# A change to a kernel

A Trainium2 kernel in raw Bass. Each change is traced through the code before it is run; then its result is given, and at the end why.

## The inputs

The reference program's inputs, by name, type and shape:

~~~text
x: float32 [3125, 128]
src: int32 [100000]
dst: int32 [100000]
edge_type_8: int32 [100000]
edge_weight1: float32 [100000, 1]
L0_gnn_W1l: float32 [128, 128]
L0_gnn_b1: float32 [128]
L0_gnn_W1r: float32 [128, 128]
L0_gnn_W2l: float32 [128, 128]
L0_gnn_b2: float32 [128]
L0_gnn_W2r: float32 [128, 128]
L1_gnn_q_w0: float32 [128, 128]
L1_gnn_q_b0: float32 [128]
L1_gnn_k_w0: float32 [128, 128]
L1_gnn_k_b0: float32 [128]
L1_gnn_v_w0: float32 [128, 128]
L1_gnn_v_b0: float32 [128]
L1_gnn_s_w0: float32 [128, 128]
L1_gnn_s_b0: float32 [128]
L1_gnn_q_w1: float32 [128, 128]
L1_gnn_q_b1: float32 [128]
L1_gnn_k_w1: float32 [128, 128]
L1_gnn_k_b1: float32 [128]
L1_gnn_v_w1: float32 [128, 128]
L1_gnn_v_b1: float32 [128]
L1_gnn_s_w1: float32 [128, 128]
L1_gnn_s_b1: float32 [128]
L2_gnn_Wq: float32 [128, 128]
L2_gnn_bq: float32 [128]
L2_gnn_Wk: float32 [128, 128]
L2_gnn_bk: float32 [128]
L2_gnn_Wv: float32 [128, 128]
L2_gnn_bv: float32 [128]
L2_gnn_Wo: float32 [128, 128]
L2_gnn_bo: float32 [128]
L2_gnn_edge_bias: float32 [8, 8]
L2_gnn_W1: float32 [128, 128]
L2_gnn_b1: float32 [128]
L2_gnn_W2: float32 [128, 128]
L2_gnn_b2: float32 [128]
L2_gnn_g1: float32 [128]
L2_gnn_be1: float32 [128]
L2_gnn_g2: float32 [128]
L2_gnn_be2: float32 [128]
L3_gnn_W1: float32 [128, 128]
L3_gnn_b1: float32 [128]
L3_gnn_W2: float32 [128, 128]
L3_gnn_b2: float32 [128]
~~~

## The kernel

This version passes the check below. Parts that the changes do not touch are left out, as marked.

~~~python
from contextlib import ExitStack
import concourse.bass as bass
from concourse import mybir
F32 = mybir.dt.float32
BF16 = mybir.dt.bfloat16
F8 = mybir.dt.float8e4
I32 = mybir.dt.int32
U8 = mybir.dt.uint8
ALU = mybir.AluOpType
ACT = mybir.ActivationFunctionType
AX = mybir.AxisListType
P = 128
N = 3125
E = 100000
D = 128
HEADS = 8
CH = D // HEADS
# ... lines 18 to 23 left out
GROUP = 7
RING = 4
LOOPS = 28
PER_WINDOW = 2
SPAN = PER_WINDOW * GROUP
GROUPS = RING * LOOPS
WINDOWS = RING // PER_WINDOW
STEPS = GROUP * GROUPS
# ... lines 32 to 36 left out
AW = D + 2 * HEADS
# ... lines 38 to 46 left out
SCALE = CH ** -0.5
# ... lines 48 to 94 left out
def gnn_kernel(nc, A):
# ... lines 96 to 102 left out
    with ctx:
        def sb(name, shape, dt=F32):
            return ctx.enter_context(nc.sbuf_tensor(name, shape, dt))
        def sem(name):
            return ctx.enter_context(nc.semaphore(name))
# ... lines 108 to 131 left out
        out_att = outs[:, :].rearrange("p (s j w) -> p s j w", s=RING, j=GROUP)
        work = sb("work", [P, 7760])
# ... lines 134 to 140 left out
        bias = sb("bias", [P, STEPS, HEADS])
# ... lines 142 to 144 left out
        ebias = sb("ebias", [P, TYPES, HEADS])
# ... lines 146 to 167 left out
        before = sb("before", [P, 1], I32)
# ... lines 169 to 173 left out
        tails = sb("tails", [P, 3, D])
# ... lines 175 to 177 left out
        head_w = sb("head_w", [P, 3, HEADS])
# ... lines 179 to 182 left out
        last_i = sb("last_i", [P, NB], I32)
        bn_st = sb("bn_st", [P, NB, 6])
        mean_var = sb("mean_var", [P, NB, 2])
        var = sb("var", [P, NB])
        root = sb("root", [P, NB])
        rinv = sb("rinv", [P, NB])
        rden = sb("rden", [P, NB, HEADS])
        fences = sb("fences", [P, RING, HEADS, GROUP + 1])
        UA = sb("UA", [P, RING, 2, HEADS, GROUP + 1])
        MS = sb("MS", [P, RING, HEADS, GROUP + 1])
        LS = sb("LS", [P, RING, HEADS, GROUP + 1])
        DE = sb("DE", [P, 2, 2, HEADS, GROUP])
        LD = sb("LD", [P, 2, HEADS, GROUP + 1])
        last_rows = arena[0:NP, 0:NB * AW]
        kvq = arena[0:NP, NB * AW:NB * AW + QBUF * PER_BANK * 3 * D].rearrange(
            "p (s i f) -> p s i f", s=QBUF, f=3 * D)
        T1 = outs[:, 0:NB * D].rearrange("p (i f) -> p i f", f=D)
        aT = work[:, 0:NODES]
        T2 = work[:, NB * D:2 * NB * D].rearrange("p (i f) -> p i f", f=D)
        KN = KEEP[:, :].rearrange("p (i f) -> p i f", f=D)
        def node_rows(k):
            w = AW if KINDS[k] == ATT else D
            return last_rows[:, 0:NB * w].rearrange("p (i f) -> p i f", f=w)
        SEVERAL = 4 * GROUP
        dstf, bound, rank, column_no, later, equal = (work[:, i * STEPS:(i + 1) * STEPS] for i in range(6))
        rank_i = bound.bitcast(I32)
        column_no_i = later.bitcast(I32)
        part_less_i = rank[:, 0:P].bitcast(I32)
        below = arena[:, 0:SEVERAL * STEPS // 4].bitcast(U8).rearrange("p (a t) -> p a t", a=SEVERAL)
        other_i = arena[:, 7 * STEPS:8 * STEPS].bitcast(I32)
        other = arena[:, 8 * STEPS:9 * STEPS]
        edges_back = arena[:, 0:4 * STEPS].bitcast(I32).rearrange("p (t c) -> p t c", c=4)
        MORE_AT = NB * P + STEPS + GROUP * TYPES * (1 + HEADS)
        bias_flat = bias[:, :, :].rearrange("p t h -> p (t h)")
        brow = bias_flat[0:1, NB * P:NB * P + 17 * D].rearrange("p (i f) -> p i f", f=D)
        LOW_AT = NB * P + STEPS
        brow_low = work[0:1, LOW_AT:LOW_AT + LINEAR * D].bitcast(BF16).rearrange("p (a i f) -> p a i f", a=2, f=D)
        brow_rest = work[0:1, LOW_AT + LINEAR * D:LOW_AT + 2 * LINEAR * D].rearrange("p (i f) -> p i f", f=D)
# ... lines 221 to 228 stand in the diff
        type_i = work[:, 6 * STEPS:7 * STEPS].bitcast(I32)
        hot_ty = work[:, NB * P + STEPS:NB * P + STEPS + GROUP * TYPES].rearrange("p (j k) -> p j k", k=TYPES)
        bias_k = work[:, NB * P + STEPS + GROUP * TYPES:MORE_AT].rearrange(
            "p (j h k) -> p j h k", k=TYPES, h=HEADS)
        left = {k: (bias_flat if k == 0 else work)[0:NP, 0:NB * D].rearrange("p (i f) -> p i f", f=D)
                for k in PICKS}
        HOT = NB * P // 2
        made_at = {0: [(bias_flat, 0), (bias_flat, HOT), (work, 2 * STEPS), (work, LOW_AT + 17 * D)],
                   1: [None] * RING + [(work, MORE_AT), (work, MORE_AT + HOT)]}
        hot_made = {k: [at and at[0][0:NP, at[1]:at[1] + HOT].bitcast(BF16).rearrange("p (i e) -> p i e", e=P)
                        for at in made_at[k]] for k in made_at}
        KEPT_AT = NB * P // 4
        kept_flat = [work[:, u * KEPT_AT:(u + 1) * KEPT_AT].bitcast(F8) for u in range(KEPT)]
        hot_kept = [a.rearrange("p (i e) -> p i e", e=P) for a in kept_flat]
        pick_at = [arena[:, PICK_AT + u * (NP + P // 2):] for u in range(RING)]
        pick_src = [a[:, 0:NP] for a in pick_at]
        pick_tile = [a[0:NP, NP:NP + P // 2].bitcast(BF16) for a in pick_at]
        def by_edge(a):
            return a.rearrange("p (f t) -> p t f", t=GROUP + 1)[:, 1:GROUP + 1, :]
        def column(a, t):
            return a.rearrange("p (f t) -> p f t", t=GROUP + 1)[:, :, t]
        banks_ps = ctx.enter_context(nc.psum_tensor("banks_ps", [P, 4 * 512], F32))
        bank = [banks_ps[:, b * 512:(b + 1) * 512] for b in range(4)]
        pair_ps = ctx.enter_context(nc.psum_tensor("pair_ps", [P, 2 * 512], F32))
        hist_ps, flag_ps = pair_ps[:, 0:512], pair_ps[:, 512:1024]
        iota_ps = flag_ps[:, 384:384 + LO]
# ... lines 255 to 261 stand in the diff
        pick_bank = [b[:, 0:3 * D].rearrange("p (a f) -> p a f", a=3)
                     for b in (bank[1], bank[2], bank[3], cin_ps, cout_ps, hist_ps)]
        source_bank = [bank[0][0:NP, u * P:(u + 1) * P] for u in range(RING)]
        s_x = [sem(f"x_loaded{b}") for b in range(NBLK)]
        s_spare = sem("spare_rows_filled")
        s_edges = sem("edges_loaded")
        s_weights = sem("weights_loaded")
        s_parts = sem("bias_parts_laid")
        s_const = sem("constants_made")
        s_zero = sem("constants_cleared")
        s_before = sem("before_loaded")
        s_flagT = sem("flags_transposed")
        s_vec = sem("vec_done")
        s_pe = sem("pe_jobs")
        s_act = sem("act_jobs")
        s_evict = sem("projections_taken")
        s_brows = sem("bias_rows_stored")
        s_brow = sem("bias_rows_spread")
        s_root = sem("roots_taken")
        s_norm = sem("norm_scaled")
        s_table = sem("tables_stored")
        s_idx = sem("indices_staged")
        s_land = [sem(f"rows_landed{s}") for s in range(RING)]
        s_window = [sem(f"windows_landed{s}") for s in range(WINDOWS)]
        s_query = sem("edge_queries_landed")
        s_laid = sem("queries_laid")
        s_order = sem("order_checked")
        s_spilled = sem("unsorted_stored")
        s_other = sem("other_edges_loaded")
        s_rank = sem("rank_steps")
        s_row = sem("ranked_rows_laid")
        s_placed = sem("ranked_rows_stored")
        s_back = sem("sorted_edges_loaded")
        s_far = sem("far_windows_summed")
        s_col = sem("pick_sources_laid")
        s_across = sem("pick_sources_turned")
        s_tile = sem("pick_tiles_numbered")
        s_onehot = sem("pick_onehots_made")
        s_small = sem("pick_onehots_narrowed")
# ... lines 301 to 304 left out
        s_on = sem("carried_on")
        s_store = [sem(f"rows_stored{s}") for s in range(RING)]
        s_agg = sem("agg_steps")
        s_att = sem("att_steps")
        s_weigh = sem("weights_exped")
        s_rows = sem("att_rows_laid")
# ... lines 311 to 356 left out
        for k in range(PASSES):
            agg_base[k], att_base[k], land_base[k], weigh_base[k] = a, t, list(l), w
            idx_base[k] = x
            x += idx_per[KINDS[k]] * GROUPS
            for s in range(RING):
                l[s] += 16 * (GROUP * LOOPS - (LOOPS - 1) * picks(k, s))
            if KINDS[k] == ATT:
                t += (A_STEPS[k] + B_STEPS) * GROUPS
                w += 3 * GROUPS
            else:
                a += STEPS
        rows_base = weigh_base
        def store_base(k):
            return 16 * LOOPS * k
        def after_a(k, g, i):
            first = A_STEPS[k] * g + B_STEPS * (g - 1)
            if isinstance(g, int) and g == 0:
                first = 0
            return first + att_base[k] + i
        def after_b(k, g, i):
            na = GROUPS if isinstance(g, int) and g == GROUPS - 1 else g + 2
# ... lines 378 to 406 left out
        def slot_out(k, s):
            return (out_att if KINDS[k] == ATT else out_plain)[:, s, :, :]
        block = ctx.enter_context(nc.Block())
        @block.vector
        def _(v):
            done = [0]
            def step(ins, mark=None):
                done[0] += 1
                ins.then_inc(s_vec, 1)
                v.wait_ge(s_vec, done[0])
                if mark:
                    MARK[mark] = done[0]
            def ready(semaphore, value):
                if not (isinstance(value, int) and value == 0):
# ... lines 421 to 423 left out
            def spread(a, b, last=D):
                b0, b1 = BLOCKS[b]
                return a[0:NP, b0:b1].unsqueeze(2).to_broadcast([NP, b1 - b0, last])
# ... lines 427 to 447 left out
            def mapped(name, src, dst, b, row, more, mark=None):
                for i in range(*BLOCKS[b]):
                    ins = v.scalar_tensor_tensor(src[0:NP, i, :], src[0:NP, i, :], mean_var[0:NP, i, 0:1],
                                                 affine[0:NP, row, :], ALU.subtract, ALU.mult)
                step(ins)
                inverse_root(name, b)
                for i in range(*BLOCKS[b]):
                    ins = v.scalar_tensor_tensor(dst[0:NP, i, :], src[0:NP, i, :], rinv[0:NP, i:i + 1], more(i),
                                                 ALU.mult, ALU.add)
                step(ins, mark)
            RANK_FIRST, RANK_EACH = 5, 2 + 3 * (STEPS // SEVERAL)
            def rank_edges():
# ... lines 460 to 466 left out
                counted(v.memset(row4[:, :], 0), 5)
                with v.Fori(0, P) as j:
                    at = j * RANK_EACH + RANK_FIRST
                    v.wait_ge(s_other, j * 16 + 16)
                    counted(v.tensor_copy(other, other_i), at + 1)
                    counted(v.tensor_scalar(bound, dstf, sort_half[:, bass.ds(j, 1)], None, ALU.add), at + 2)
                    v.nop(nofuse=True)
                    wide = [P, SEVERAL, STEPS]
                    with v.Fori(0, STEPS // SEVERAL) as a:
                        mine = bass.ds(a * SEVERAL, SEVERAL)
                        n = at + a * 3 + 2
                        counted(v.tensor_tensor(below, bound[:, mine].unsqueeze(2).to_broadcast(wide),
                                                other.unsqueeze(1).to_broadcast(wide), ALU.is_gt), n + 1)
                        counted(v.tensor_reduce(sort_below[:, :], below, AX.X, ALU.add), n + 2)
                        counted(v.tensor_tensor(rank[:, mine], rank[:, mine], sort_below[:, :], ALU.add), n + 3)
                first = RANK_FIRST + P * RANK_EACH
                with v.Fori(0, STEPS) as t:
                    n = t * 3 + first
                    one = bass.ds(t, 1)
                    counted(v.tensor_scalar(later, column_no, column_no[:, one], None, ALU.is_gt), n + 1)
                    counted(v.scalar_tensor_tensor(equal, dstf, dstf[:, one], later, ALU.is_equal, ALU.mult), n + 2)
                    counted(v.tensor_tensor(rank, rank, equal, ALU.add), n + 3)
                first += 3 * STEPS
                counted(v.tensor_copy(rank_i, rank), first + 1)
                def row_of(t):
                    one = bass.ds(t, 1)
                    v.tensor_copy(row4[:, 0:1], src_i[:, one])
                    v.tensor_copy(row4[:, 1:2], dst_i[:, one])
                    v.tensor_copy(row4[:, 2:3], type_i[:, one])
                    v.tensor_copy(rank_one[:, :], rank_i[:, one]).then_inc(s_row, 1)
                row_of(0)
                with v.Fori(1, STEPS) as t:
                    v.wait_ge(s_placed, t * 16)
                    row_of(t)
                v.wait_ge(s_back, 32)
                v.tensor_copy(src_i[:, :], edges_back[:, :, 0])
                v.tensor_copy(dst_i[:, :], edges_back[:, :, 1])
                counted(v.tensor_copy(type_i[:, :], edges_back[:, :, 2]), first + 2)
# ... lines 505 to 510 stand in the diff
                    if b == 0:
                        v.wait_ge(s_spare, 16)
                    v.wait_ge(s_x[b], 32)
                    moments("h0", XR, b)
                    rectified(XR, H, b)
                elif stage == 1:
                    inverse_root("h0", b)
            v.wait_ge(s_const, 5)
            v.wait_ge(s_edges, 16 * 9)
            v.wait_ge(s_before, 32)
            step(v.tensor_copy(dstf, dst_i[:, :]))
            step(v.tensor_copy(small[:, 0:1], before[:, :]))
            step(v.tensor_tensor(equal[:, 0:1], dstf[:, 0:1], small[:, 0:1], ALU.is_lt))
            step(v.tensor_tensor(equal[:, 1:STEPS], dstf[:, 1:STEPS], dstf[:, 0:STEPS - 1], ALU.is_lt))
            step(v.memset(carT[:, 1, :], 1.0))
            step(v.tensor_reduce(small[:, 9:10], equal, AX.X, ALU.max), "disorder")
            v.wait_ge(s_order, 1)
            step(v.tensor_scalar(unsorted_i[:, :], flag_ps[:, 301:302], 0.0, None, ALU.is_gt), "order")
            unsorted = v.value_load(unsorted_i[0:1, 0:1], min_val=0, max_val=1)
            with v.If(unsorted > 0):
                rank_edges()
            step(v.tensor_copy(dstf, dst_i[:, :]), "ordered")
            step(v.memset(out_plain[:, RING - 1, GROUP - 1, :], 0.0))
            step(v.memset(window, 0.0))
            step(v.memset(zero_bf[:, :], 0.0))
            step(v.memset(same[:, 0:1], 0.0))
            step(v.tensor_tensor(same[:, 1:STEPS], dstf[:, 1:STEPS], dstf[:, 0:STEPS - 1], ALU.is_equal))
            step(v.tensor_scalar(fence[:, :], same[:, :], -1.0, -NEG, ALU.add, ALU.mult))
            step(v.tensor_copy(small[:, 0:1], before[:, :]))
            step(v.tensor_tensor(small[:, 1:2], dstf[:, 0:1], small[:, 0:1], ALU.is_equal))
            step(v.tensor_tensor(small[:, 2:3], dstf[:, 0:1], dstf[:, STEPS - 1:STEPS], ALU.is_equal))
            step(v.tensor_tensor(small[:, 3:4], small[:, 1:2], small[:, 2:3], ALU.mult))
            step(v.tensor_copy(tails[:, 1, :], small[:, 1:2].to_broadcast([P, P])))
            step(v.tensor_copy(tails[:, 0, :], small[:, 3:4].to_broadcast([P, P])), "whole")
            step(v.tensor_tensor(typef, dstf, dstf[:, 0:1].to_broadcast([P, STEPS]), ALU.is_equal))
            step(v.tensor_reduce(small[:, 7:8], typef, AX.X, ALU.add))
            step(v.tensor_copy(small[:, 8:9], part_i[:, :]))
            step(v.tensor_copy(tile_base[:, :], first_i[:, :]))
# ... lines 549 to 554 left out
            ahead = work[:, 5 * STEPS:6 * STEPS].rearrange("p (g j) -> p g j", j=SPAN)
            step(v.tensor_tensor(ahead, by_window, by_window[:, :, 0:1].to_broadcast([P, STEPS // SPAN, SPAN]),
# ... lines 557 to 563 left out
            def plain_group(k, it, s):
# ... lines 565 to 567 left out
                picked = units(k, s) if not (isinstance(it, int) and it == 0) else []
# ... lines 569 to 572 left out
                ops = (ALU.mult, ALU.add) if KINDS[k] == SUM else (ALU.add, ALU.max)
# ... lines 574 to 590 left out
            def one_hot(k, it, s, piece):
# ... lines 592 to 597 left out
                ins = v.tensor_tensor(hot_made[k][u][:, t0:t1, :],
                                      pick_tile[u % RING].unsqueeze(1).to_broadcast([NP, PIECE, P]),
# ... lines 600 to 607 left out
            def take_apart(k):
# ... lines 609 to 613 left out
                step(v.tensor_copy(tile_no, lo_iota[0:NP, 1:NB + 1].unsqueeze(2).to_broadcast([NP, NB, P])))
# ... lines 615 to 620 left out
            def hots(it, s, part):
# ... lines 622 to 626 left out
                v.tensor_tensor(hot[:, b, :, :],
                                lohi[:, part, bass.ds(first, GROUP)].unsqueeze(2).to_broadcast([P, GROUP, width]),
                                iota_ps[:, 0:width].unsqueeze(1).to_broadcast([P, GROUP, width]),
                                ALU.is_equal).then_inc(s_hot, 1)
            def edge_bias(it, s, part):
# ... lines 632 to 634 left out
                if part == 0:
                    v.tensor_tensor(hot_ty[:, :, :],
                                    typef[:, bass.ds(first, GROUP)].unsqueeze(2).to_broadcast([P, GROUP, TYPES]),
                                    iota_ps[:, 0:TYPES].unsqueeze(1).to_broadcast([P, GROUP, TYPES]),
                                    ALU.is_equal).then_inc(s_bias, 1)
                elif part == 1:
                    v.tensor_tensor(bias_k,
                                    hot_ty.unsqueeze(2).to_broadcast([P, GROUP, HEADS, TYPES]),
                                    ebias_ps.unsqueeze(1).to_broadcast([P, GROUP, HEADS, TYPES]),
                                    ALU.mult).then_inc(s_bias, 1)
                else:
                    v.tensor_reduce(bias[:, bass.ds(first, GROUP), :], bias_k, AX.X, ALU.add).then_inc(s_bias, 1)
            def part_a(k, it, s, g):
                b = s % 2
                n = 0
                def chain(ins):
                    nonlocal n
                    n += 1
                    ins.then_inc(s_att, 1)
                    v.wait_ge(s_att, after_a(k, g, n))
                first = it * (RING * GROUP) + s * GROUP
                wide = [P, GROUP, D]
                v.wait_ge(s_laid, g + (att_number(k) * GROUPS + 1))
                v.nop(nofuse=True)
                chain(v.copy_predicated(prod, near_late[:, s, :].unsqueeze(2).to_broadcast(wide),
                                        next_q.unsqueeze(1).to_broadcast(wide)))
                v.wait_ge(s_land[s], landed(k, it, s))
                chain(v.tensor_tensor(prod, prod, ring[:, s, :, 0:D], ALU.mult))
                scores = UA[:, s, 1, :, 1:GROUP + 1].rearrange("p h j -> p j h")
                chain(v.tensor_reduce(scores, prod.rearrange("p j (h c) -> p j h c", c=CH), AX.X, ALU.add))
                if k == 4:
                    chain(v.tensor_tensor(scores, scores, bias[:, bass.ds(first, GROUP), :], ALU.add))
                v.wait_ge(s_idx, g * 4 + (idx_base[k] + 4))
                chain(v.tensor_tensor_scan(flat(MS[:, s, :, :]), flat(fences[:, s, :, :]),
                                           flat(UA[:, s, 1, :, :]), 0.0, ALU.add, ALU.max))
                chain(v.tensor_tensor(UA[:, s, 0, :, 1:GROUP + 1], MS[:, s, :, 0:GROUP],
                                      fences[:, s, :, 1:GROUP + 1], ALU.add))
                chain(v.tensor_tensor(DE[:, b, :, :, :], UA[:, s, :, :, 1:GROUP + 1],
                                      MS[:, s, :, 1:GROUP + 1].unsqueeze(1).to_broadcast([P, 2, HEADS, GROUP]),
                                      ALU.subtract))
                assert n == A_STEPS[k]
            def flat(a):
                return a.rearrange("p h t -> p (h t)")
            def part_b(k, it, s, g):
                b = s % 2
                n = 0
                def chain(ins):
                    nonlocal n
                    n += 1
                    ins.then_inc(s_att, 1)
                    v.wait_ge(s_att, after_b(k, g, n))
                v.wait_ge(s_weigh, g * 3 + (weigh_base[k] + 3))
                v.wait_ge(s_on, g + (att_number(k) * GROUPS + 1))
                chain(v.tensor_tensor_scan(flat(LS[:, s, :, :]), flat(LD[:, b, :, :]), flat(LA[b][:, :, :]),
                                           0.0, ALU.mult, ALU.add))
# ... lines 690 to 700 stand in the diff
                turned = cin_ps[:, 0:3 * P].rearrange("p (a q) -> p a q", a=3)
                if KINDS[k] == SUM:
                    step(v.tensor_tensor_scan(carT[:, 0, :], whole[:, :], turned[:, 0, :], 0.0, ALU.mult, ALU.add))
                elif KINDS[k] == MAX:
                    step(v.tensor_tensor_scan(carT[:, 0, :], fenceT[:, :], turned[:, 0, :], NEG, ALU.add, ALU.max))
                else:
                    m = carT[:, 1, :]
                    step(v.tensor_tensor_scan(m, fenceT[:, :], turned[:, 1, :], 0.0, ALU.add, ALU.max))
                    step(v.tensor_copy(carE[:, 0, 0:1], fenceT[:, 0:1]))
                    step(v.tensor_tensor(carE[:, 0, 1:P], m[:, 0:P - 1], fenceT[:, 1:P], ALU.add))
                    step(v.tensor_tensor(carE[:, 0, :], carE[:, 0, :], m, ALU.subtract))
                    step(v.tensor_tensor(carE[:, 1, :], turned[:, 1, :], m, ALU.subtract), f"carry_in{k}")
                    v.wait_ge(s_cexp, att_number(k) + 1)
                    for i in (0, 2):
                        step(v.tensor_tensor(carT[:, i, :], turned[:, i, :], carE[:, 1, :], ALU.mult))
                        step(v.tensor_tensor_scan(carT[:, i, :], carE[:, 0, :], carT[:, i, :], 0.0,
                                                  ALU.mult, ALU.add))
                for i in (0, 1, 2) if KINDS[k] == ATT else (0,):
                    by_max = KINDS[k] == MAX or i == 1
                    step(v.memset(tails[:, i, 0:1], NEG if by_max else 0.0))
                    step(v.tensor_tensor(tails[:, i, 1:P], carT[:, i, 0:P - 1], (contF if by_max else contT)[:, 1:P],
                                         ALU.add if by_max else ALU.mult), f"carry{k}")
            def join_heads(k):
                v.wait_ge(s_cout, k + 1)
                if KINDS[k] != ATT:
                    v.wait_ge(s_head, 16 * (k + 1))
                    step(v.tensor_tensor(head[:, 0:D], head[:, 0:D], cout_ps[:, 0:D],
                                         ALU.add if KINDS[k] == SUM else ALU.max), f"head{k}")
                    return
                before_o, before_m, before_l = (cout_ps[:, i * P:(i + 1) * P].rearrange("p (h c) -> p h c", c=CH)
                                                for i in range(3))
                mx, dn = head[:, D:D + HEADS], head[:, D + HEADS:AW]
                wide = [P, HEADS, CH]
                step(v.tensor_copy(head_w[:, 2, :], before_m[:, :, 0]))
                v.wait_ge(s_head, 16 * (k + 1))
                step(v.tensor_tensor(head_w[:, 0, :], mx, head_w[:, 2, :], ALU.max))
                step(v.tensor_tensor(head_w[:, 1, :], mx, head_w[:, 0, :], ALU.subtract))
                step(v.tensor_tensor(head_w[:, 2, :], head_w[:, 2, :], head_w[:, 0, :], ALU.subtract), f"head_in{k}")
                v.wait_ge(s_hexp, att_number(k) + 1)
                old, new = head_w[:, 2, :], head_w[:, 1, :]
                vals = head[:, 0:D].rearrange("p (h c) -> p h c", c=CH)
                more = tails[:, 0, :].rearrange("p (h c) -> p h c", c=CH)
                step(v.tensor_tensor(vals, vals, new.unsqueeze(2).to_broadcast(wide), ALU.mult))
                step(v.tensor_tensor(more, before_o, old.unsqueeze(2).to_broadcast(wide), ALU.mult))
                step(v.tensor_tensor(vals, vals, more, ALU.add))
                step(v.tensor_tensor(dn, dn, new, ALU.mult))
                step(v.tensor_tensor(old, old, before_l[:, :, 0], ALU.mult))
                step(v.tensor_tensor(dn, dn, old, ALU.add))
                step(v.tensor_copy(mx, head_w[:, 0, :]), f"head{k}")
            def finish_setup():
# ... lines 751 to 753 left out
                step(v.tensor_scalar(late[:, :], work[:, 5 * STEPS:6 * STEPS], 0.0, small[:, 6:7], ALU.is_gt, ALU.mult),
# ... lines 755 to 759 left out
                step(v.tensor_scalar(contF[:, :], contT[:, :], -1.0, -NEG, ALU.add, ALU.mult))
                step(v.tensor_scalar(fenceT[:, :], whole[:, :], -1.0, -NEG, ALU.add, ALU.mult))
# ... lines 762 to 765 left out
                step(v.memset(ones_bf[:, :], 1.0))
            def prepare_weights():
                v.wait_ge(s_weights, 16 * N_WEIGHTS)
                step(v.tensor_copy(ebias_ps, ebias[:, :, :].rearrange("p k h -> p h k")))
                for name in ("L1_gnn_q_w0", "L1_gnn_q_w1", "L2_gnn_Wq"):
                    step(v.tensor_scalar(W[:, wi[name], :], W[:, wi[name], :], SCALE, None, ALU.mult))
                for name in ("L1_gnn_q_b0", "L1_gnn_q_b1", "L2_gnn_bq"):
                    step(v.tensor_scalar(brow[:, bi[name], :], brow[:, bi[name], :], SCALE, None, ALU.mult))
                parts = brow3[0:1, :, :], brow_low[:, 0, :, :], brow_low[:, 1, :, :]
                rest = brow[:, 0:LINEAR, :]
                for i, part in enumerate(parts):
                    step(v.tensor_copy(part, rest), "biases")
                    if i < 2:
                        step(v.tensor_tensor(brow_rest, rest, part, ALU.subtract))
                        rest = brow_rest
            def run_pass(k):
                if KINDS[k] != ATT:
                    for s in range(RING):
                        if s == 1:
                            take_apart(k)
                        plain_group(k, 0, s)
                    more = [(LOOPS // 2, finish_setup), (LOOPS * 3 // 4, prepare_weights)] if k == 0 else []
                    begin = 1
                    for end, prepare in more + [(LOOPS - 1, None)]:
                        for it in range(begin, end):
                            for s in range(RING):
                                plain_group(k, it, s)
                        if prepare:
                            prepare()
                        begin = end
                    for s in range(RING):
                        plain_group(k, LOOPS - 1, s)
                    v.wait_ge(s_agg, agg_base[k] + STEPS)
                else:
                    part_a(k, 0, 0, 0)
                    for s in range(RING):
                        att_group(k, 0, s)
                    for it in range(1, LOOPS):
# ... lines 804 to 810 stand in the diff
                             f"tails{k}")
            def att_group(k, it, s):
                g = it * RING + s
                if not (isinstance(it, int) and g == GROUPS - 1):
                    s1 = (s + 1) % RING
                    part_a(k, it + (1 if s == RING - 1 else 0), s1, g + 1)
                part_b(k, it, s, g)
            def degrees():
                v.wait_ge(s_hist, GROUPS + 2)
                step(v.tensor_copy(deg_sb[:, :], hist_ps[0:HI, 0:LO]))
                step(v.memset(hist_tmp[:, :], 1.0))
                step(v.tensor_tensor_scan(end_sb[:, :], hist_tmp[:, :], deg_sb[:, :], 0.0, ALU.mult, ALU.add),
                     "row_totals")
                v.wait_ge(s_off, 1)
                step(v.tensor_copy(small[0:HI, 4:5], flag_ps[0:HI, 256:257]))
                step(v.tensor_scalar(end_sb[:, :], end_sb[:, :], small[0:HI, 4:5], None, ALU.add), "info")
            deg, end, has, per_degree, tmp_n = (info[0:NP, i, :] for i in range(5))
            def node_tables():
                v.wait_ge(s_infold, 32)
                step(v.tensor_scalar(end, end, -1.0, 0.0, ALU.add, ALU.max))
                step(v.tensor_copy(last_i[0:NP, :], end), "last")
                step(v.tensor_scalar(has, deg, 1.0, None, ALU.min))
                step(v.tensor_scalar(tmp_n, deg, 1.0, None, ALU.max))
                step(v.reciprocal(tmp_n, tmp_n))
                step(v.tensor_tensor(per_degree, tmp_n, has, ALU.mult))
            def joined(k, b, name):
                v.wait_ge(s_node[b], node_count(k, b))
                rows3 = tiles(node_rows(k), b)
                weight = per_degree if KINDS[k] == SUM else has
                step(v.tensor_tensor(rows3, rows3, spread(weight, b), ALU.mult),
                     f"{name}_{b}" if KINDS[k] == SUM else None)
                if KINDS[k] == MAX:
                    step(v.tensor_tensor(rows3, rows3, tiles(H, b), ALU.add), f"{name}_{b}")
            def attended(k, b, mark=None):
                b0, b1 = BLOCKS[b]
                v.wait_ge(s_node[b], node_count(k, b))
                rows3 = tiles(node_rows(k), b)
                r3 = rden[0:NP, b0:b1, :]
                dens = rows3[:, :, D + HEADS:AW]
                if k == 4:
                    step(v.tensor_scalar(dens, dens, 1e-16, None, ALU.add))
                step(v.reciprocal(r3, dens))
                step(v.tensor_tensor(r3, r3, spread(has, b, HEADS), ALU.mult))
                vals = rows3[:, :, 0:D].rearrange("p i (h c) -> p i h c", c=CH)
                step(v.tensor_tensor(vals, vals, r3.unsqueeze(3).to_broadcast([NP, b1 - b0, HEADS, CH]), ALU.mult),
# ... lines 856 to 877 left out
                ps = bank[j % 4][0:NP, 0:(b1 - b0) * D].rearrange("p (i f) -> p i f", f=D)
                step(v.tensor_tensor(tiles(dst, b), ps, tiles(KN, b), ALU.add), f"{name}_{b}")
            def with_residual(name, dst, residual, b):
                b0, b1 = BLOCKS[b]
                j = JOB[name, b][0]
                v.wait_ge(s_pe, j + 1)
                ps = bank[j % 4][0:NP, 0:(b1 - b0) * D].rearrange("p (i f) -> p i f", f=D)
                v.tensor_tensor(tiles(dst, b), ps, tiles(residual, b), ALU.add).then_inc(s_evict, 1)
                v.wait_ge(s_evict, TAKEN[j])
            def plus(dst, a, b, mark=None):
                step(v.tensor_tensor(dst, dst, a, ALU.add), mark)
            run_pass(0)
            degrees()
            carry_scan(0)
            join_heads(0)
            node_tables()
            for stage, b in ordered("sage1", 0, 1):
                if stage == 0:
                    joined(0, b, "agg0")
                else:
                    joined_terms("lin0", "xw0", H, b)
            v.wait_ge(s_brows, 16)
            run_pass(1)
            carry_scan(1)
            join_heads(1)
            for stage, b in ordered("sage2", 4, 3, 2, 0, 5, 1):
                if stage == 0:
                    joined(1, b, "agg1")
                elif stage == 1:
                    joined_terms("lin1", "xw1", T2, b)
                elif stage == 5:
                    projected(2, "qkvs2", b, 4)
                elif stage == 2:
                    v.wait_ge(s_act, job_end("lin1", b))
                    plus(tiles(XR, b), tiles(T2, b), b)
                    moments("in2", XR, b)
                    rectified(XR, H, b)
                elif stage == 3:
                    inverse_root("in2", b)
# ... lines 917 to 923 stand in the diff
            join_heads(2)
            for stage, b in out_last("conv1"):
                if stage == 0:
                    attended(2, b)
                    plus(tiles(node_rows(2), b)[:, :, 0:D], tiles(KN, b), b, f"in3_{b}")
                else:
                    projected(3, "qkvs3", b, 4)
            clear_carries(3, "qkvs3")
            run_pass(3)
            carry_scan(3)
            join_heads(3)
            for stage, b in out_last("conv2"):
                if stage == 3:
                    projected(4, "qkv4", b, 3)
                elif stage == 0:
                    attended(3, b)
                    plus(tiles(XR, b), tiles(KN, b), b)
                    plus(tiles(XR, b), tiles(node_rows(3), b)[:, :, 0:D], b)
                    moments("in4", XR, b)
                    rectified(XR, H, b)
                elif stage == 1:
                    inverse_root("in4", b)
            xr3 = XR[0:NP, :, :]
            step(v.tensor_tensor(xr3, xr3, affine[0:NP, 3, :].unsqueeze(1).to_broadcast([NP, NB, D]), ALU.add))
            clear_carries(4, "qkv4")
            run_pass(4)
            carry_scan(4)
            join_heads(4)
            for stage, b in in_stages("graph"):
                if stage == 0:
                    attended(4, b, f"att4_{b}")
                elif stage == 2:
                    with_residual("wo4", T1, H, b)
                    moments("ffn4", T1, b)
                elif stage == 3:
                    mapped("ffn4", T1, T2, b, 0, lambda i: affine[0:NP, 1, :], f"ffn4_{b}")
                elif stage == 7:
                    with_residual("down4", T1, T2, b)
                    moments("out4", T1, b)
# ... lines 963 to 984 left out
        def _(act):
# ... lines 986 to 1007 left out
            def scale_rows(name, b):
                act.wait_ge(s_vec, MARK[f"rinv_{name}_{b}"])
                for i in range(*BLOCKS[b]):
                    ins = act.activation(H[0:NP, i, :], H[0:NP, i, :], ACT.Copy, scale=rinv[0:NP, i:i + 1])
                ins.then_inc(s_norm, 1)
                scaled[0] += 1
                NORM[name, b] = scaled[0]
            def stage_group(k, it, s, far=False):
                first = it * (RING * GROUP) + s * GROUP
                act.copy(near_idx[:, s, 0, :], src_i[:, bass.ds(first, GROUP)]).then_inc(s_idx, 1)
                if KINDS[k] == ATT:
                    act.copy(near_late[:, s, :], late[:, bass.ds(first, GROUP)]).then_inc(s_idx, 1)
                    act.activation(near_idx[:, s, 1, :], dst_i[:, bass.ds(first, GROUP)], ACT.Copy,
                                   scale=2.0 if far else 1.0).then_inc(s_idx, 1)
                    act.copy(fences[:, s, :, 1:GROUP + 1],
                             fence[:, bass.ds(first, GROUP)].unsqueeze(1).to_broadcast([P, HEADS, GROUP]))\
                        .then_inc(s_idx, 1)
            def number_tiles(k, it, s):
                (u, j), n = made(k, s)[0], made_number(k, it, s)
                at = it * (RING * GROUP) + (s * GROUP + j)
                act.copy(pick_src[u % RING], src_i[:, at:at + 1].to_broadcast([P, NP])).then_inc(s_col, 1)
                act.wait_ge(s_across, n + 1)
                act.activation(pick_tile[u % RING], source_bank[u % RING], ACT.Relu, bias=tile_base[0:NP, 0:1])\
                    .then_inc(s_tile, 1)
            def narrow(k, it, s):
                (u, _), n = made(k, s)[0], made_number(k, it, s)
                act.wait_ge(s_onehot, n + 1)
                if n:
                    act.wait_ge(s_kept, 16 * n)
                act.copy(hot_small[:, :], hot_made[k][u].rearrange("p i e -> p (i e)"), saturate=False)\
                    .then_inc(s_small, 1)
            def weigh(k, s, g):
                b = s % 2
                act.wait_ge(s_att, after_a(k, g, A_STEPS[k]))
                act.activation(LD[:, b, :, 1:GROUP + 1], DE[:, b, 0, :, :], ACT.Exp).then_inc(s_weigh, 1)
                act.activation(LA[b][:, :, 1:GROUP + 1], DE[:, b, 1, :, :], ACT.Exp).then_inc(s_weigh, 1)
                act.activation(dB[b].rearrange("p (h c t) -> p h c t", h=HEADS, c=CH)[:, :, :, 1:GROUP + 1],
                               DE[:, b, 0, :, :].unsqueeze(2).to_broadcast([P, HEADS, CH, GROUP]), ACT.Exp)\
# ... lines 1046 to 1058 stand in the diff
                         LS[:, s, :, 1:GROUP + 1].rearrange("p h j -> p j h")).then_inc(s_rows, 1)
            def lay_queries(k, it, s, g, far):
                done = g + (att_number(k) * GROUPS + 1)
                act.copy(UA[:, s, 1, :, 0], MS[:, (s - 1) % RING, :, GROUP])
                at = s // PER_WINDOW
                if far:
                    act.wait_ge(s_query, done * (16 * GROUP))
                    act.copy(prod, far_q).then_inc(s_laid, 1)
                else:
                    act.wait_ge(s_window[at], it * 16 + (att_number(k) * LOOPS + 1) * 16)
                    if s % PER_WINDOW == 0:
                        act.copy(next_q, window[:, at, D:2 * D])
                    act.copy(prod, window[:, at, 0:D].unsqueeze(1).to_broadcast([P, GROUP, D])).then_inc(s_laid, 1)
            def att_pass(k, far):
                for s in range(RING):
                    stage_group(k, 0, s, far)
                lay_queries(k, 0, 0, 0, far)
                act.wait_ge(s_vec, MARK[f"cleared{k}"])
                carry_on(RING - 1, 0)
                weigh(k, 0, 0)
                lay_queries(k, 0, 1, 1, far)
                def groups(it):
                    for s in range(RING):
                        g = it * RING + s
                        weigh(k, (s + 1) % RING, g + 1)
                        lay_queries(k, it + (s + 2) // RING, (s + 2) % RING, g + 2, far)
                        lay_rows(k, it, s, g)
                        stage_group(k, it + 1, s, far)
                if far:
                    with act.Fori(0, LOOPS - 1) as it:
                        groups(it)
                else:
                    for it in range(LOOPS - 1):
                        groups(it)
                for s in range(RING):
                    g = (LOOPS - 1) * RING + s
                    if s + 1 < RING:
                        weigh(k, s + 1, g + 1)
# ... lines 1097 to 1201 left out
        def _(pe):
# ... lines 1203 to 1212 left out
            def linear(name, b, xt, w_at, xt_name, b_at=None):
                b0, b1 = BLOCKS[b]
                ps = open_bank(JOB[name, b][0])[0:NP, 0:(b1 - b0) * D]
                if b_at is not None:
                    pe.matmul(ps.rearrange("p (i f) -> p i f", f=D), ones_bf[:, 0:NP],
                              brow3[:, b_at, :].unsqueeze(1).to_broadcast([3, b1 - b0, D]), start=True, stop=False)
# ... lines 1219 to 1230 left out
            def carry_turns(k):
                n = 3 if KINDS[k] == ATT else 1
                if KINDS[k] == ATT:
                    pe.wait_ge(s_vec, MARK[f"tails{k}"])
                else:
                    pe.wait_ge(s_agg, agg_base[k] + STEPS)
                for i in range(n):
                    src = tails[:, i, :] if KINDS[k] == ATT else out_plain[:, RING - 1, GROUP - 1, :]
# ... lines 1239 to 1241 left out
                for i in range(n):
                    ins = pe.transpose(cout_ps[:, i * P:(i + 1) * P], tails[:, i, :], ident[:, :])
# ... lines 1244 to 1307 left out
            pe.matmul(flag_ps[:, P:2 * P], tails[:, 1, :], ident[:, :], start=True, stop=True)
            pe.matmul(flag_ps[:, 0:P], tails[:, 0, :], ident[:, :], start=True, stop=True).then_inc(s_flagT, 1)
# ... lines 1310 to 1397 left out
        def _(sp):
# ... lines 1399 to 1422 left out
            for i, n in enumerate(B_ORDER):
                sp.dma_start(brow[:, i, :], A[n].unsqueeze(0)).then_inc(s_weights, 16)
# ... lines 1425 to 1429 left out
            sp.dma_start(colb[:, :], A["L2_gnn_b1"].unsqueeze(1), allow_slow_non_contiguous=True)\
                .then_inc(s_weights, 16)
            def store_rows(k):
                w = AW if KINDS[k] == ATT else D
                dst = rows[KINDS[k]].rearrange("(p t) f -> p (t f)", t=STEPS)
                for it in range(LOOPS):
                    for s in range(RING):
                        g = it * RING + s
                        if KINDS[k] == ATT:
                            sp.wait_ge(s_rows, g * 3 + (rows_base[k] + 3))
# ... lines 1440 to 1531 left out
        def _(pool):
# ... lines 1533 to 1555 left out
            def far_group(k, it, s):
# ... lines 1557 to 1559 left out
                if not (isinstance(it, int) and g == 0):
                    pool.wait_ge(s_laid, g + att_number(k) * GROUPS)
# ... lines 1562 to 1659 left out
~~~

## The check

Each version is built for the chip and then run in the instruction-level simulator with its race detector on. The run must end, and the outputs must be finite and agree with the reference within bounds. A version can fail by a data race, a semaphore race, a deadlock, NaN or inf, wrong values, a read of memory that it has not written, or a refusal by the build. The simulator fills memory that was never written with NaN and refuses most reads of bytes that still belong to an earlier tile.

## Change 1, to the kernel above

~~~diff
--- before.py
+++ after.py
@@ -221,8 +221,7 @@
         bias_row = work[:, 7760 - 4 * D:7760]
         GD, GS = GROUP * D, (GROUP + 1) * D
         far_q = work[:, 0:GD].rearrange("p (j f) -> p j f", j=GROUP)
-        msg = [work[:, GD + b * GS:GD + (b + 1) * GS] for b in range(2)]
-        OS = [work[:, GD + (2 + b) * GS:GD + (3 + b) * GS] for b in range(2)]
+        dB = [work[:, GD + b * GS:GD + (b + 1) * GS] for b in range(2)]
         lohi = work[:, 0:2 * STEPS].rearrange("p (a t) -> p a t", a=2)
         lohi_i = work[:, 2 * STEPS:4 * STEPS].bitcast(I32).rearrange("p (a t) -> p a t", a=2)
         typef = work[:, NB * P:NB * P + STEPS]
@@ -255,7 +254,7 @@
         ebias_ps = flag_ps[:, 448:448 + HEADS * TYPES].rearrange("p (h k) -> p h k", k=TYPES)
         cin_ps = ctx.enter_context(nc.psum_tensor("cin_ps", [P, 512], F32))
         cout_ps = ctx.enter_context(nc.psum_tensor("cout_ps", [P, 512], F32))
-        dB = [banks_ps[:, b * GS:(b + 1) * GS] for b in range(2)]
+        msg, OS = (banks_ps[:, b * GS:(b + 1) * GS] for b in range(2))
         prod = pair_ps[:, 0:GD].rearrange("p (j f) -> p j f", j=GROUP)
         next_q = pair_ps[:, GD:GS]
         LA = [ps[:, 0:HEADS * (GROUP + 1)].rearrange("p (h t) -> p h t", h=HEADS) for ps in (cin_ps, cout_ps)]
@@ -505,6 +504,7 @@
             step(v.memset(src_i[:, :], 0))
             step(v.memset(dst_i[:, :], N))
             step(v.memset(type_i[:, :], 0))
+            step(v.memset(next_q, 0.0))
             step(v.memset(before[:, :], -1), "pads")
             for stage, b in in_stages("start"):
                 if stage == 0:
@@ -690,11 +690,11 @@
                 vals = ring[:, s, :, D:2 * D].rearrange("p j (h c) -> p j h c", c=CH)
                 wts = LA[b][:, :, 1:GROUP + 1].rearrange("p h j -> p j h").unsqueeze(3).to_broadcast(
                     [P, GROUP, HEADS, CH])
-                chain(v.tensor_tensor(by_edge(msg[b]).rearrange("p j (h c) -> p j h c", c=CH), vals, wts,
+                chain(v.tensor_tensor(by_edge(msg).rearrange("p j (h c) -> p j h c", c=CH), vals, wts,
                                       ALU.mult))
-                if not (isinstance(g, int) and g < 2):
-                    v.wait_ge(s_rows, g * 3 + (rows_base[k] - 3))
-                chain(v.tensor_tensor_scan(OS[b], dB[b], msg[b], 0.0, ALU.mult, ALU.add))
+                if not (isinstance(g, int) and g == 0):
+                    v.wait_ge(s_rows, g * 3 + (rows_base[k] - 2))
+                chain(v.tensor_tensor_scan(OS, dB[b], msg, 0.0, ALU.mult, ALU.add))
                 assert n == B_STEPS
             def carry_scan(k):
                 v.wait_ge(s_cin, cin_count(k))
@@ -804,7 +804,7 @@
                         for s in range(RING):
                             att_group(k, it, s)
                     b = (RING - 1) % 2
-                    step(v.tensor_copy(tails[:, 0, :], column(OS[b], GROUP)))
+                    step(v.tensor_copy(tails[:, 0, :], column(OS, GROUP)))
                     for i, a in ((1, MS), (2, LS)):
                         step(v.tensor_copy(tails[:, i, :].rearrange("p (h c) -> p h c", c=CH),
                                            a[:, RING - 1, :, GROUP].unsqueeze(2).to_broadcast([P, HEADS, CH])),
@@ -917,7 +917,7 @@
             def clear_carries(k, name):
                 v.wait_ge(s_evict, job_end(name, NBLK - 1))
                 step(v.memset(banks_ps[:, :], 0.0))
-                step(v.memset(work[:, GD:GD + 4 * GS], 0.0), f"cleared{k}")
+                step(v.memset(work[:, GD:GD + 2 * GS], 0.0), f"cleared{k}")
             clear_carries(2, "qkvs2")
             run_pass(2)
             carry_scan(2)
@@ -1046,13 +1046,13 @@
                     .then_inc(s_weigh, 1)
             def carry_on(s, to):
                 act.copy(LA[to][:, :, 0], LS[:, s, :, GROUP])
-                act.copy(column(msg[to], 0), column(OS[1 - to], GROUP)).then_inc(s_on, 1)
+                act.copy(column(msg, 0), column(OS, GROUP)).then_inc(s_on, 1)
             def lay_rows(k, it, s, g):
                 act.wait_ge(s_att, after_b(k, g, B_STEPS))
                 if not (isinstance(it, int) and g == GROUPS - 1):
                     carry_on(s, 1 - s % 2)
                 act.wait_ge(s_store[s], it * 16 + store_base(k))
-                act.copy(out_att[:, s, :, 0:D], by_edge(OS[s % 2])).then_inc(s_rows, 1)
+                act.copy(out_att[:, s, :, 0:D], by_edge(OS)).then_inc(s_rows, 1)
                 act.copy(out_att[:, s, :, D:D + HEADS],
                          MS[:, s, :, 1:GROUP + 1].rearrange("p h j -> p j h")).then_inc(s_rows, 1)
                 act.copy(out_att[:, s, :, D + HEADS:AW],
~~~

### Trace

1. The hunks in order.
 - Hunk 1: `msg` and `OS` leave `work`; `dB` becomes two buffers, `work[:, GD + b * GS:...]`. GD = 7·128 = 896 and GS = 8·128 = 1024, so `dB[0]` is 896:1920 and `dB[1]` is 1920:2944.
 - Hunk 2: `msg, OS` become single buffers in `banks_ps`. `msg` is columns 0:1024 (banks 0, 1) and `OS` is 1024:2048 (banks 2, 3).
 - Hunk 3: a new `v.memset(next_q, 0.0)` on `pair_ps[:, 896:1024]`, before "pads".
 - Hunk 4: `part_b` uses the single buffers. Its wait becomes `g * 3 + (rows_base[k] - 2)` and is skipped only for g = 0.
 - Hunk 5: `tails` is read from the single `OS`.
 - Hunk 6: the clear of `work` shrinks to 2·GS.
 - Hunk 7: `carry_on` and `lay_rows` on ACT use the single buffers.

2. Names and legality. The generator yields exactly two views, so the unpacking succeeds. No printed use of `msg[...]`, `OS[...]` or a PSUM `dB` remains. The scan `v.tensor_tensor_scan(OS, dB[b], msg, ...)` has one SBUF and one PSUM input. The Trainium skill's PSUM page allows VectorE at most one PSUM tensor input, and before the change `dB` was that one. The multiply reads `vals` from `ring` (SBUF) and `wts` from `LA` (PSUM): again one. All PSUM writes are fp32. ACT's copy from `OS` to `msg` is PSUM to PSUM, and ScalarE may both read and write there. No allocation grows.

3. Who fills the boundary columns? The layout is (f t) with t = 8, and column 0 is where a scan restarts. `weigh` writes `dB` columns 1..7 only, so column 0 must be zero. `clear_carries` runs `v.memset(work[:, GD:GD + 2 * GS], 0.0)` over 896:2944, exactly the two `dB` buffers. `v.memset(banks_ps[:, :], 0.0)` covers all of `msg` and `OS`. ACT waits for `MARK[f"cleared{k}"]` before `carry_on(RING - 1, 0)`, which then puts zeros from `column(OS, GROUP)` into `msg` column 0. The first scan therefore reads only written values, and a zero in `dB` column 0 makes each feature start from its carry as before.

4. Reuse of `msg`. For g = 0, the multiply fills columns 1..7, the scan reads all of `msg`, and its completion reaches `after_b(k, 0, B_STEPS)`. ACT's `lay_rows` waits for that value before `carry_on` writes column 0. For g = 1, vector waits `s_on` >= 2 plus the pass base before its multiply; that second increment is the carry taken from group 0. Columns 1..7 cannot be overwritten early, because vector's own `chain` wait has ended scan 0. A middle trip, g = 50, is the same: `s_on` reaches 51 by the carry after group 49. At g = 111, `carry_on` is skipped after the group and no later `part_b` needs it. No open edge is left here.

5. Reuse of `OS`. Could scan g overwrite rows that ACT still copies? `lay_rows` adds three to `s_rows` per group, and the first of them belongs to `act.copy(out_att[:, s, :, 0:D], by_edge(OS))`. For g = 1 the wait is base + 1, the first increment of group 0. For g = 50 it is base + 148, and 3·49 + 1 = 148. For g = 111 it is base + 331 = 3·110 + 1. Only one engine increments, and the skill's PSUM page calls ScalarE's queue strict FIFO, with engine-attached updates fired on completion. The count is exact. `carry_on`'s read of `OS` is covered by `s_on`.
 At g = 0 of a later pass, the copy of the previous pass's last rows lies before the attended rows and projections from which this pass is formed; some of those links are in lines left out. `clear_carries` also waits for `s_evict`.

6. Reuse of `dB`. `weigh(g + 1)` writes the buffer last read by scan g - 1. It waits for `after_a(k, g + 1, A_STEPS)`, and vector's order is part_a(g), part_b(g - 1), part_a(g + 1), so that count comes after scan g - 1. Scan g + 1 reads after `s_weigh` reaches its third increment, the `dB` one. The double buffering is kept.

7. Does the tighter `s_rows` wait close a cycle? ACT runs weigh(g + 1), lay_queries(g + 2), lay_rows(g). Vector runs part_a(g + 1), part_b(g), part_a(g + 2), part_b(g + 1).
 - part_a(g + 2) needs `s_laid` from lay_queries(g + 2), which ACT issues before lay_rows(g).
 - part_b(g + 1) needs weigh(g + 1) and the first copy of lay_rows(g).
 - lay_rows(g) needs part_b(g) and the store four groups back (`s_store[s]`, `it * 16`), whose rows are complete by then.
 Every edge points backwards, so it ends. The last ACT trips skip weigh past group 111, and part_b(111) needs lay_rows(110), which needs part_b(110) and the store four groups back.

8. PSUM banks in the steady loop. While ACT copies `OS` (banks 2, 3) in lay_rows(g), vector may be in the multiply for g + 1, which writes banks 0, 1 and reads `LA`. Those banks are different. The scan that touches banks 2, 3 waits for the copy. `carry_on` touches banks 0 to 3, but until `s_on` vector is in `part_a`, which uses `pair_ps` only. During scan g + 1, ACT may run weigh(g + 2), which now writes `dB` to SBUF and `LA` of the other parity, in the other of `cin_ps` and `cout_ps`. No pair meets.

9. The end of a pass. After part_b(111), vector runs `v.tensor_copy(tails[:, 0, :], column(OS, GROUP))` with no wait on `s_rows`. ACT's lay_rows(111) is released by the same scan and reads `by_edge(OS)`. Both read banks 2, 3 at about the same time, where before they read SBUF. Is it a data race? Neither writes, so the bytes agree in either order and no value can change. The PSUM page, however, says that ScalarE and VectorE reads of one bank and quadrant collide on silicon, reads against reads included. Whether the check counts two reads as a bank conflict is not printed. This remains the one real exposure.

10. After those reads, the next writer of banks 2, 3 is PE for the following projections. Those use rows gathered from the stored table, so they follow the last `s_rows` and the last store. The transposes of `tails` go to `cin_ps` and `cout_ps`, not to these banks.

11. The added memset. `next_q` is columns 384:512 of `flag_ps`, shared with `iota_ps` and `ebias_ps`. The memset runs in the opening vector code. `ebias_ps` is written much later by `prepare_weights` on the same engine. The writer of `iota_ps` is in lines left out. The printed PE writes to `flag_ps` use columns 0:256 and transpose `tails`, which vector fills far later. The step adds one to `done`, and the marks are recorded after it, so printed waits by `MARK` shift with it. `counted` in `rank_edges` starts from its own constants, and its body is left out. On the far path `lay_queries` does not write `next_q`, and `copy_predicated` reads the columns shared with `iota_ps` and `ebias_ps`.

12. Weighing. Carry, row and weight hand-overs are all counted correctly, the clears match the moved buffers, and operands are legal. The riskiest new access is the single `OS`, closed by `v.wait_ge(s_rows, g * 3 + (rows_base[k] - 2))`. The only fault that could be met is the unordered pair of reads at the pass end, a bank conflict (B) if two reads count. As no byte is written there, a pass is the likelier forecast.

Verdict before the run: it passes the check (chance of passing: 62 in 100).

### Result

The version failed with a data race.

~~~text
PsumBankConflict: PSUM bank conflict (core 0): Activation READ(banks_ps) and the earlier DVE READ(banks_ps) both use PSUM bank 2, partitions 0-31, and nothing orders them: the earlier instruction is DVE instruction #4578 and engine Activation is only synchronized with DVE instructions through #4577.
Prior Instruction I-10231 : DVE TensorCopy wait:S[att_steps]>=1008 out=[dt.float32@tails_set:[[384, 128], [1, 128]]] in=[dt.float32@banks_ps_set+1031:[[2048, 128], [8, 128]]]  update:S[vec_done]++1
Current Instruction I-25940 : ACT TensorCopy wait:S[rows_stored3]>=1328 out=[dt.float32@outs_set+3024:[[4032, 128], [144, 7], [1, 128]]] in=[dt.float32@banks_ps_set+1025:[[2048, 128], [1, 7], [8, 128]]]  update:S[att_rows_laid]++1
~~~

## Trying a fix

Step 9: DVE's `tails` copy waits only `att_steps` 1008 = 9·112; ACT's OS copy waits `rows_stored3` 1328 = 16·27 + 896, in pass 2. Both read bank 2 unordered. DVE must await the last group's first row increment, 3·111 + 1 = 334 past the base.

~~~diff
--- before.py
+++ after.py
@@ -804,5 +804,5 @@
                         for s in range(RING):
                             att_group(k, it, s)
-                    b = (RING - 1) % 2
+                    v.wait_ge(s_rows, rows_base[k] + 3 * GROUPS - 2)
                     step(v.tensor_copy(tails[:, 0, :], column(OS, GROUP)))
                     for i, a in ((1, MS), (2, LS)):
~~~

The wait puts DVE's read behind ACT's last copy out of `OS`, in every attended pass, and also orders the later clear and PE work behind that copy. ACT needs only part_b(111) and an earlier store for it, so no cycle forms. The two later `s_rows` increments follow the counted one on ACT, so the wait is safe. The removed `b` has no printed use. A hidden bank conflict in projections or later passes is the remaining risk. Chance of passing: 88 in 100.

The patched version passed the check.

The run confirms that waiting for ACT's first row increment of the last group removes the conflict; the patched version was not run on a chip. It cures the fault, since the two reads can no longer overlap. It gives up the overlap of ACT's `OS` copy with vector's copies into `tails`, those of `MS` and `LS` in SBUF included. Alternatively, ACT could wait for vector's read through `s_vec` before its last copy out of `OS`; that variant was not run.

## Why change 1 failed

The deciding rule comes from the message, and the Trainium skill's PSUM page agrees: two engines may not use one bank and quadrant at once, reads against reads included. Before the change both reads of `OS` were of SBUF, where that rule does not apply, so these lines needed no order. Overlapping reads on a chip would raise `PSUM_COLLISION` and mostly return wrong data (not run here).

The trace in hindsight. Step 9 went wrong. It found the exact pair, then argued "Neither writes, so the bytes agree in either order and no value can change", which is the rule for a data race in SBUF. In the same step it cited the PSUM page's "reads against reads included", and that page also says that colliding readers mostly get wrong data. The check's printed list does not name PSUM bank conflicts, so step 9 was right that the counting of two reads is not printed; the run shows that the check does count them. Step 12 repeated the error with "As no byte is written there".

The recounted numbers of steps 4 and 5 hold: 51 for `s_on` at g = 50, and 148 and 331 for `s_rows`. Step 8 is right for the steady loop that it covers. Step 11 leaves the order of the memset against the writer of `iota_ps` open; the patched version keeps that memset and passes.

To carry over. When a buffer moves from SBUF into PSUM, list every pair of accesses by different engines to the banks that it now occupies, two reads and accesses to other buffers in those banks included, up to the end of the pass. Find what orders each pair that shares a bank and a quadrant; an unordered pair is a conflict even if both only read.
